# A change to a kernel

A Trainium2 kernel in raw Bass. Each change is traced through the code before it is run; then its result is given, and at the end why.

## The inputs

From the reference program:

~~~python
kernel_name = 'mk_perceiver_d2_seqx_r2_d7f2dc'
~~~

The reference program's inputs, by name, type and shape:

~~~text
x: float32 [1, 512, 512]
ctx_1024: float32 [1, 8192, 512]
mask_S2_ik0: int32 [8192]
L0_xattn_qkv_w: float32 [1536, 512]
L0_xattn_proj_w: float32 [512, 512]
L0_xattn_proj_b: float32 [512]
L0_attn_sin: float32 [2048, 32]
L0_attn_cos: float32 [2048, 32]
L0_attn_decay: float32 [16, 2, 1]
L0_attn_Wq: float32 [512, 512]
L0_attn_Wv: float32 [512, 512]
L0_attn_Wo: float32 [512, 512]
L0_attn_Wg: float32 [512, 512]
L0_attn_ln_g: float32 [512]
L0_attn_ln_b: float32 [512]
L0_ffn_w_gate: float32 [1536, 512]
L0_ffn_w_up: float32 [1536, 512]
L0_ffn_w_down: float32 [512, 1536]
L1_xattn_Wq: float32 [512, 512]
L1_xattn_Wkv: float32 [64, 512]
L1_xattn_Wc: float32 [512, 512]
L1_attn_W_in: float32 [2320, 512]
L1_attn_conv_w: float32 [1280, 4]
L1_attn_conv_b: float32 [1280]
L1_attn_dt_bias: float32 [16]
L1_attn_A_log: float32 [16]
L1_attn_D: float32 [16]
L1_attn_norm_w: float32 [1024]
L1_attn_W_out: float32 [512, 1024]
L1_ffn_w1: float32 [2048, 512]
L1_ffn_conv_w: float32 [2048, 1, 3]
L1_ffn_conv_b: float32 [2048]
L1_ffn_w2: float32 [512, 2048]
~~~

## The kernel

This version passes the check below. Parts that the changes do not touch are left out, as marked.

~~~python
from contextlib import ExitStack
import concourse.bass as bass
from concourse import mybir
F32 = mybir.dt.float32
F16 = mybir.dt.float16
BF16 = mybir.dt.bfloat16
I32 = mybir.dt.int32
U32 = mybir.dt.uint32
ALU = mybir.AluOpType
ACT = mybir.ActivationFunctionType
AX = mybir.AxisListType
RMAX = bass.bass_isa.ReduceOp.max
RADD = bass.bass_isa.ReduceOp.add
P = 128
D = 512
DT = D // P
N = 512
NT = N // P
M = 8192
MT = M // P
CH = 4
NCH = MT // CH
PAIRS = NCH // 2
# ... lines 24 to 28 left out
ATT_H = 16
DH = D // ATT_H
# ... lines 31 to 82 left out
def perceiver_kernel(nc, a, out):
    ctx = ExitStack()
    with ctx:
        def sb(name, shape, dt):
            return ctx.enter_context(nc.sbuf_tensor(name, shape, dt))
        def sem(name):
            return ctx.enter_context(nc.semaphore(name))
        X = sb("X", [P, NT, D], F32)
        XN = sb("XN", [P, NT, D], F32)
        XT = sb("XT", [P, DT, N], F32)
        IDENT = sb("IDENT", [P, P], F32)
        ONES = sb("ONES", [P, P], F32)
        MEANW = sb("MEANW", [P, P], F32)
        UPPER = sb("UPPER", [P, P], F32)
        IDENTB = sb("IDENTB", [P, P], BF16)
        FUTUREB = sb("FUTUREB", [P, P], BF16)
        ZROW = sb("ZROW", [1, D], F16)
        MASKI = sb("MASKI", [P, MT], I32)
# ... lines 101 to 107 stand in the diff
        STD = sb("STD", [P, NT], F32)
        RSTD = sb("RSTD", [P, NT], F32)
        COLS = sb("COLS", [P, 64], F32)
        SM = sb("SM", [P, 64], F32)
        arena = sb("arena", [P, 178 * 256], F32)
        PS = ctx.enter_context(nc.psum_tensor("PS", [P, 8, 512], F32))
        def view(at, shape, dt=F32):
            size = 2 if dt in (F16, BF16) else 4
            n = 1
            for s in shape:
                n *= s
            v = arena[:, at // 4:(at + n * size) // 4]
            if dt != F32:
                v = v.bitcast(dt)
            if len(shape) == 1:
                return v
            if len(shape) == 2:
                return v.rearrange("p (a b) -> p a b", a=shape[0])
            return v.rearrange("p (a b c) -> p a b c", a=shape[0], b=shape[1])
# ... lines 127 to 137 stand in the diff
        pool_marks = sem("pool_marks")
        w_in = {i: sem(f"w_in{i}") for i in (0, 1, 3, 4)}
# ... lines 140 to 156 left out
        def settle(eng):
            eng.sem_inc(settled, 1)
        def norm_tile(dve, stage, t):
            n = NT * stage + t + 1
            dve.bn_stats(STATS[:, t, :], X[:, t, :]).then_inc(ln_stats, 1)
# ... lines 162 to 164 left out
            dve.reciprocal(RSTD[:, t:t + 1], STD[:, t:t + 1]).then_inc(ln_rstd, 1)
# ... lines 166 to 168 left out
        def norm_act(act, stage):
            for t in range(NT):
                act.wait_ge(ln_var, NT * stage + t + 1)
                act.activation(STD[:, t:t + 1], MV[:, t, 1:2], ACT.Sqrt, bias=EPSC[:, 0:1]).then_inc(ln_std, 1)
        def add_tile(dve, stage, t, scale=None):
# ... lines 174 to 196 left out
        def transpose_x_act(act, stage):
            for c in range(DT):
                act.wait_ge(xt_psum, DT * stage + c + 1)
                act.copy(XT[:, c, :], PS[:, c, :]).then_inc(xt_ready, 1)
# ... lines 201 to 214 left out
        def split_x_act(act, stage):
            for c in range(DT):
                act.wait_ge(xt_psum, DT * stage + c + 1)
                act.copy(XT_HI[:, c, :], PS[:, c, :]).then_inc(xt_hi, 1)
        def split_x_dve(dve, before):
            for c in range(DT):
                dve.wait_ge(xt_hi, DT * before + c + 1)
                dve.tensor_tensor(XT_LO[:, c, :], PS[:, c, :], XT_HI[:, c, :], ALU.subtract).then_inc(xt_ready, 1)
        ST = view(0, [MT, N])
        CR = view(128 * K, [2, CH, 512])
        CHI = view(144 * K, [2, CH, 512], F16)
        CLO = view(152 * K, [2, CH, 512], F16)
        QHI = view(160 * K, [DT, N], F16)
        QLO = view(164 * K, [DT, N], F16)
        PHI = view(160 * K, [CH, N], F16)
# ... lines 230 to 236 stand in the diff
        PROJT = XN
        WVT = XT
        O = view(0, [NT, D])
        Z = view(8 * K, [DT, D])
        BIAS = view(16 * K, [D])
# ... lines 242 to 250 left out
        s0_scores = sem("s0_scores")
        s0_max = sem("s0_max")
        s0_copied = sem("s0_copied")
        s0_row = [sem("s0_row0"), sem("s0_row1")]
        s0_shift = sem("s0_shift")
        s0_exp = sem("s0_exp")
        s0_p_hi = sem("s0_p_hi")
        s0_p_lo = sem("s0_p_lo")
        s0_sum = sem("s0_sum")
# ... lines 260 to 266 stand in the diff
        ctxT = a["ctxT"]
        ctx_rows = a["ctx"].rearrange("(k j p) c -> k p j c", j=CH, p=P)
        BANKS = 8
        AHEAD_SPLIT = 2
        AHEAD_TILES = CH + 1
        AHEAD_BANK = BANKS
        def s0_sp(sp):
            for h in range(2):
# ... lines 275 to 278 left out
                if h == 0:
                    sp.dma_start(X[:, :, :], a["x"].rearrange("(t p) c -> p t c", p=P)).then_inc(x_in, 16)
            sp.dma_start(MASKI[:, :], a["mask"]).then_inc(small_in, 16)
            sp.wait_ge(pool_marks, POOL_MARK["s0_primed"])
            with sp.Fori(0, PAIRS) as i:
                for b in range(2):
                    sp.wait_ge(s0_hi, i * 2 + b + 1)
                    sp.wait_ge(s0_lo, i * 2 + b + 1)
                    sp.dma_start(CR[:, b], a["ctxT"][i * 2 + b]).then_inc(s0_chunk[b], 16)
            sp.dma_start(WVT[:, :, :], a["wvT0"].rearrange("(t p) c -> p t c", p=P)).then_inc(w_in[0], 16)
            sp.dma_start(PROJT[:, :, :], a["projT0"].rearrange("(t p) c -> p t c", p=P)).then_inc(w_in[0], 16)
            sp.wait_ge(s0_hi, NCH + AHEAD_SPLIT)
# ... lines 291 to 298 stand in the diff
            s1_loads(sp)
            s2_loads(sp)
        def setup_pool(pool, link):
            link(pool.memset(IDENT[:, :], 0.0))
            link(pool.affine_select(out=IDENT[:, :], in_=IDENT[:, :], compare_op=ALU.not_equal, fill=1.0,
# ... lines 304 to 311 left out
            link(pool.memset(MEANW[:, :], 1.0 / D))
            link(pool.memset(EPSC[:, :], EPS))
# ... lines 314 to 322 stand in the diff
            with pool.Fori(0, PAIRS) as i:
                for b in range(2):
                    c = i * 2 + b
                    pool.wait_ge(s0_chunk[b], i * 16 + 16)
                    pool.wait_ge(s0_scores, c * CH + 1)
                    settle(pool)
# ... lines 329 to 351 stand in the diff
                act.wait_ge(s0_wqk_psum, c + 1)
                act.copy(WQK[:, c, :], PS[:, 4 + c, :]).then_inc(s0_wqk, 1)
            transpose_x_act(act, 0)
# ... lines 355 to 377 stand in the diff
                if c:
                    add_round(act, c - 1)
            norm_act(act, 1)
        def s0_dve(dve, link):
# ... lines 382 to 384 left out
            dve.tensor_scalar(MASK[:, :], MASKI[:, :], 0.0, None, ALU.not_equal).then_inc(dve_marks, 1)
            for c in range(DT):
                dve.wait_ge(s0_q_hi, c + 1)
                dve.scalar_tensor_tensor(out=QLO[:, c, :], in0=PS[:, c, :], scalar=Q_SCALE, in1=QHI[:, c, :],
                                         op0=ALU.mult, op1=ALU.subtract).then_inc(s0_q_lo, 1)
            dve.memset(RUNMAX, -3.0e38).then_inc(s0_max, 1)
            with dve.Fori(0, PAIRS) as i:
# ... lines 392 to 421 stand in the diff
                dve.tensor_scalar(O[:, t, :], PS[:, t, :], COLS[:, t:t + 1], None, ALU.mult).then_inc(s0_o, 1)
            for p in range(4):
# ... lines 424 to 430 left out
        def s0_pe(pe):
# ... lines 432 to 449 left out
            with pe.Fori(0, PAIRS) as i:
                for b in range(2):
                    c = i * 2 + b
                    pe.wait_ge(s0_hi, c + 1 + AHEAD_SPLIT)
                    pe.wait_ge(s0_lo, c + 1 + AHEAD_SPLIT)
# ... lines 455 to 460 stand in the diff
                            pe.matmul(bank, CHI[:, b, e, cols], QHI[:, e, :], start=(e == 0), stop=False)
                            pe.matmul(bank, CHI[:, b, e, cols], QLO[:, e, :], start=False, stop=False)
                            ins = pe.matmul(bank, CLO[:, b, e, cols], QHI[:, e, :], start=False,
# ... lines 464 to 477 stand in the diff
                            cols = slice(t * P, (t + 1) * P)
                            pe.matmul(PS[:, t, :], PHI[:, j, cols], CHI[:, b, j, :], start=False, stop=False)
                            pe.matmul(PS[:, t, :], PHI[:, j, cols], CLO[:, b, j, :], start=False, stop=False)
                            ins = pe.matmul(PS[:, t, :], PLO[:, j, cols], CHI[:, b, j, :], start=False, stop=False)
                        ins.then_inc(s0_pv, 1)
            for t in range(NT):
                ins = pe.matmul(PS[:, t, :], ZROW[:, 0:P], ZROW[:, :], start=False, stop=True)
            ins.then_inc(pe_marks, 1)
            pe.wait_ge(s0_sum, MT + 1)
            for t in range(NT):
                ins = pe.matmul(PS[:, 4, t:t + 1], PSUMS[:, t * P:(t + 1) * P], ONES[:, 0:1], start=True, stop=True)
            ins.then_inc(pe_marks, 1)
# ... lines 490 to 526 left out
        def s1_pool(pool, link):
            scale_pieces(pool, 0, 9)
            pool.wait_ge(s1_abs, 8)
            pool.partition_all_reduce(COLS[:, 56:64], COLS[:, 48:56], P, RADD).then_inc(pool_marks, 1)
        def s1_act(act, link):
# ... lines 532 to 535 left out
            for e in range(DT):
                for r in (2 * e, 2 * e + 1):
                    act.wait_ge(raw_in[r % 2], 16 * (r // 2 + 1))
                    act.activation(WABS[:, r % 2, :], WABS[:, r % 2, :], ACT.Abs,
                                   accum_out=COLS[:, 48 + r:49 + r]).then_inc(s1_abs, 1)
# ... lines 541 to 551 left out
            act.wait_ge(pe_marks, PE_MARK["s1_var"])
            act.activation(RSTDB, PS[:, 5, :], ACT.Sqrt, bias=EPSC[:, 0:1]).then_inc(act_marks, 1)
            norm_act(act, 2)
        def s1_dve(dve, link):
            requantise(dve, link, 4)
            dve.wait_ge(w_in[1], 7 * 16)
            for e in range(DT):
                dve.wait_ge(s1_proj, 3 * e + 1)
                dve.tensor_tensor_scan(STATE[:, e, :], LAM[:, e:e + 1].to_broadcast([P, N]), PS[:, (3 * e) % 8, :],
                                       0.0, ALU.mult, ALU.add).then_inc(s1_state, 1)
# ... lines 562 to 567 left out
            dve.wait_ge(pe_marks, PE_MARK["s1_mean"])
            for e in range(DT):
                dve.tensor_tensor(Y[:, e, :], Y[:, e, :], PS[:, 4, :], ALU.subtract).then_inc(s1_cent, 1)
            dve.wait_ge(act_marks, ACT_MARK["s1_std"])
            dve.reciprocal(RSTDB, RSTDB).then_inc(dve_marks, 1)
# ... lines 573 to 750 left out
        def s2_dve(dve, link):
# ... lines 752 to 764 left out
            dve.tensor_reduce(AM[:, 0:1], TILE_MAG[:, 0, 0:NT], AX.X, ALU.max).then_inc(s2_mag, 1)
            scale_of(0)
            link(dve.tensor_scalar(XN[:, :, :], XN[:, :, :], RC[:, 0:1], ROUND, ALU.mult, ALU.add))
            for t in range(NT):
                dve.tensor_scalar(XN[:, t, :], XN[:, t, :], ROUND, SC[:, 0:1], ALU.subtract, ALU.mult).then_inc(ln_xn, 1)
# ... lines 770 to 779 left out
            dve.tensor_reduce(AM[:, 1:2], TILE_MAG[:, 0, :], AX.X, ALU.max).then_inc(s2_mag, 1)
# ... lines 781 to 798 left out
            dve.tensor_reduce(AM[:, 2:3], TILE_MAG[:, 0, 0:SLICES], AX.X, ALU.max).then_inc(s2_mag, 1)
# ... lines 800 to 803 left out
            dve.tensor_reduce(AM[:, 3:4], TILE_MAG[:, 1, :], AX.X, ALU.max).then_inc(s2_mag, 1)
# ... lines 805 to 813 left out
            dve.tensor_reduce(AM[:, 4:5], TILE_MAG[:, 1, 0:SLICES], AX.X, ALU.max).then_inc(s2_mag, 1)
# ... lines 815 to 854 left out
        WV1 = view(96 * K, [DT, P])
        WC1 = view(98 * K, [DT, D])
        CR3 = view(106 * K, [2, CH, 512])
        CHI3 = view(122 * K, [2, CH, 512], F16)
# ... lines 859 to 866 stand in the diff
        IDX8 = view(171 * K, [2, NT, 8], U32)
        TOPV = view(172 * K, [NCH, NT])
        TOPI = view(172 * K + 512, [NCH, NT])
        FROM_END = view(173 * K, [NCH, NT], I32)
# ... lines 871 to 892 stand in the diff
        s3_tern = sem("s3_tern")
        s3_win = [sem("s3_win0"), sem("s3_win1")]
# ... lines 895 to 897 left out
        s3_piece = sem("s3_piece")
# ... lines 899 to 905 stand in the diff
        s3_scores = sem("s3_scores")
# ... lines 907 to 909 left out
        s3_memt_psum = sem("s3_memt_psum")
# ... lines 911 to 923 stand in the diff
            sp.dma_start(WQ1, a["Wq1T"].rearrange("(t p) c -> p t c", p=P)).then_inc(w_in[3], 16)
            sp.dma_start(WK1, a["Wk1T"].rearrange("(t p) c -> p t c", p=P)).then_inc(w_in[3], 16)
            sp.dma_start(WV1, a["Wv1T"].rearrange("(t p) c -> p t c", p=P)).then_inc(w_in[3], 16)
            sp.dma_start(WC1, a["Wc1T"].rearrange("(t p) c -> p t c", p=P)).then_inc(w_in[3], 16)
            sp.wait_ge(pool_marks, POOL_MARK["s3_primed"])
            sp.wait_ge(s2_up_psum, F0T)
            with sp.Fori(0, PAIRS) as i:
# ... lines 931 to 935 left out
                for b in range(2):
                    sp.wait_ge(s3_win_lo, i * 2 + b + 1)
# ... lines 938 to 952 stand in the diff
            pool.sem_inc(s3_clip, 1)
            pool.sem_inc(s3_win_lo, 2)
            pool.sem_inc(s3_scores, AHEAD_TILES)
            pool.sem_inc(s3_idx, AHEAD_BANK)
            pool.sem_inc(pool_marks, 1)
            pool.wait_ge(s2_up_psum, F0T)
            with pool.Fori(0, PAIRS) as i:
                for b in range(2):
# ... lines 961 to 963 left out
                    settle(pool)
                    pool.tensor_scalar(CHI3[:, b], CR3[:, b], 1.0, 0.0, ALU.mult, ALU.add).then_inc(s3_hi, 1)
                    pool.wait_ge(s3_hi, c + 1 + AHEAD_SPLIT)
                    pool.tensor_tensor(CLO3[:, b], CR3[:, b], CHI3[:, b], ALU.subtract).then_inc(s3_lo, 1)
                    pool.wait_ge(s3_win_hi, c + 1)
# ... lines 969 to 993 stand in the diff
                    act.wait_ge(s3_win[b], i * 16 + 16)
                    act.activation(WINRAW[b], WINRAW[b], ACT.Copy, scale=W_UP).then_inc(s3_win_up, 1)
                    act.wait_ge(s3_win_up, c + 1)
                    act.activation(WINH[:, c, :], WINRAW[b], ACT.Copy).then_inc(s3_win_hi, 1)
# ... lines 998 to 1018 stand in the diff
                dve.wait_ge(s3_q_hi, e + 1)
                dve.tensor_tensor(QLO3[:, e, :], PS[:, 4 + e, :], QHI3[:, e, :], ALU.subtract).then_inc(s3_q_lo, 1)
            with dve.Fori(0, PAIRS) as i:
                for b in range(2):
                    c = i * 2 + b
                    for t in range(NT):
                        dve.wait_ge(s3_scores, c * CH + t + 1 + AHEAD_TILES)
# ... lines 1026 to 1032 left out
                    dve.wait_ge(s3_idx, c * CH + CH + AHEAD_BANK)
                    dve.tensor_copy(TOPI[:, c, :], IDX8[:, b, :, 0])
                dve.wait_ge(s3_piece, i * 16 + 16)
                dve.tensor_scalar(TMID, TRAW, W_RECIP[:, bass.ds(i, 1)], 1.0, ALU.mult, ALU.min).then_inc(s3_clip, 1)
                dve.wait_ge(s3_clip, i + 2)
                dve.tensor_scalar(TMID, TMID, -1.0, ROUND, ALU.max, ALU.add).then_inc(s3_whole, 1)
                dve.wait_ge(s3_whole, i + 1)
                dve.tensor_scalar(W12B[:, i, :], TMID, ROUND, None, ALU.subtract).then_inc(s3_tern, 1)
            dve.wait_ge(pool_marks, POOL_MARK["s3_iota"])
            link(dve.tensor_copy(FROM_ENDF, FROM_END))
            link(dve.tensor_reduce(BEST, TOPV.rearrange("p c t -> p t c"), AX.X, ALU.max))
            link(dve.tensor_tensor(TOPI, FROM_ENDF, TOPI, ALU.subtract))
            link(dve.tensor_tensor(TOPV, TOPV, BEST.unsqueeze(1).to_broadcast([P, NCH, NT]), ALU.is_equal))
            link(dve.tensor_tensor(TOPI, TOPI, TOPV, ALU.mult))
# ... lines 1047 to 1084 stand in the diff
        def s3_pe(pe):
            pe.wait_ge(w_in[3], 64)
            for e in range(DT):
                for c in range(DT):
                    if e == 0:
                        pe.wait_ge(xt_ready, DT * 3 + c + 1)
                    ins = pe.matmul(PS[:, 4 + e, :], WQ1[:, c, e * P:(e + 1) * P], XT[:, c, :],
# ... lines 1092 to 1097 stand in the diff
                    pe.wait_ge(s3_hi, c + 1 + AHEAD_SPLIT)
                    pe.wait_ge(s3_lo, c + 1 + AHEAD_SPLIT)
                    for t in range(NT):
                        pe.wait_ge(s3_idx, c * CH + t + 1)
                        bank = PS[:, b * CH + t, :]
# ... lines 1103 to 1109 left out
            pe.wait_ge(s3_idx, MT + AHEAD_BANK)
            keep_warm(pe, 7, 6)
            pe.wait_ge(s3_mem, 16 * NT)
            for c in range(DT):
                for t in range(NT):
                    ins = pe.transpose(PS[:, c, t * P:(t + 1) * P], MEM[:, t, c * P:(c + 1) * P], IDENT[:, :])
                ins.then_inc(s3_memt_psum, 1)
            pe.wait_ge(s3_memt, DT)
            for c in range(DT):
                ins = pe.matmul(PS[:, 4, :], WK1[:, c, :], MEMT[:, c, :], start=(c == 0), stop=(c == DT - 1))
# ... lines 1120 to 1180 stand in the diff
                    ins = pe.matmul(PS[:, 4 + t, :], ATTT[:, c, t * P:(t + 1) * P], WC1[:, c, :],
                                    start=(c == 0), stop=(c == DT - 1))
# ... lines 1183 to 1217 left out
        NLA = view(SMALL + 2304, [NT, SSM_H])
# ... lines 1219 to 1254 left out
        def s4_pool(pool, link):
            pool.wait_ge(x_done, NT * 4)
            pool.memset(XBC[:, :, 0:3], 0.0).then_inc(pool_marks, 1)
            pool.wait_ge(act_marks, ACT_MARK["s4_ela"])
# ... lines 1259 to 1284 left out
        def s4_act(act, link):
# ... lines 1286 to 1305 left out
            for q in range(NT):
                if q:
                    act.wait_ge(s4_intra, q)
                for h in range(SSM_H):
                    act.wait_ge(s4_decay_psum, (SSM_H * q + h) // 4 + 1)
                    ins = act.activation(DECAY[:, h, :], PS[:, 4 + h // 4, (h % 4) * P:(h % 4 + 1) * P], ACT.Exp,
                                         bias=NLA[:, q, h:h + 1])
# ... lines 1313 to 1406 left out
        def s4_pe(pe):
# ... lines 1408 to 1424 left out
            for g in range(2 * NT):
# ... lines 1426 to 1428 left out
                rows, cols = slice(t * P, (t + 1) * P), slice(half * 512, (half + 1) * 512)
# ... lines 1430 to 1486 left out
            for t in range(NT):
                for c in range(IT):
                    rows = slice(t * P, (t + 1) * P)
# ... lines 1490 to 1504 left out
        FCB = view(1 * K, [F1T])
# ... lines 1506 to 1542 left out
        def s5_act(act, link):
# ... lines 1544 to 1548 left out
            for g in range(F1T + 2):
                if g < F1T:
                    act.wait_ge(s5_h, g + 1)
                    act.activation(CO[:, g, :], HT[:, g, 0:N], ACT.Identity, scale=FCW[:, g, 0:1],
                                   bias=FCB[:, g:g + 1]).then_inc(s5_tap0, 1)
# ... lines 1554 to 1687 left out
~~~

## The check

Each version is built for the chip and then run in the instruction-level simulator with its race detector on. The run must end, and the outputs must be finite and agree with the reference within bounds. A version can fail by a data race, a semaphore race, a deadlock, NaN or inf, wrong values, a read of memory that it has not written, or a refusal by the build. The simulator fills memory that was never written with NaN and refuses most reads of bytes that still belong to an earlier tile.

## Change 1, to the kernel above

~~~diff
--- before.py
+++ after.py
@@ -101,7 +101,6 @@
         MASK = sb("MASK", [P, MT], F32)
         W_RECIP = sb("W_RECIP", [P, 8], F32)
         W_MEAN = sb("W_MEAN", [P, 2], F32)
-        MASKC = sb("MASKC", [P, 2, CH], F32)
         EPSC = sb("EPSC", [P, 1], F32)
         STATS = sb("STATS", [P, NT, 6], F32)
         MV = sb("MV", [P, NT, 2], F32)
@@ -127,11 +126,11 @@
         K = 1024
         def marks(*names):
             return {name: n + 1 for n, name in enumerate(names)}
-        PE_MARK = marks("s0_close", "s0_den", "s1_mean", "s1_var", "s4_dt_psum", "s4_sums", "s5_row_psum", "s5_mag_psum", "s5_scale_psum")
-        DVE_MARK = marks("s0_mask", "s1_rstd", "w_scale", "s3_memidx", "s4_dtb", "s4_dta", "s4_sums_read", "s4_la", "s5_xinv", "s5_row", "s5_scale",
+        PE_MARK = marks("s0_turned", "s0_spread", "s0_close", "s0_den", "s1_mean", "s1_var", "s4_dt_psum", "s4_sums", "s5_row_psum", "s5_mag_psum", "s5_scale_psum")
+        DVE_MARK = marks("s0_mask", "s0_colmax", "s1_rstd", "w_scale", "s3_memidx", "s4_dtb", "s4_dta", "s4_sums_read", "s4_la", "s5_xinv", "s5_row", "s5_scale",
                           "s5_out_scale")
-        ACT_MARK = marks("s1_std", "s3_mks_hi", "s4_softplus", "s4_ela", "s4_rms")
-        POOL_MARK = marks("s0_primed", "const_ready", "s1_wall", "s3_primed", "s3_iota", "s3_ones", "s4_pad", "s4_wout", "s5_pad")
+        ACT_MARK = marks("s1_std", "s4_softplus", "s4_ela", "s4_rms")
+        POOL_MARK = marks("s0_primed", "const_ready", "s1_wall", "s3_primed", "s3_iota", "s4_pad", "s4_wout", "s5_pad")
         pe_marks = sem("pe_marks")
         dve_marks = sem("dve_marks")
         act_marks = sem("act_marks")
@@ -230,7 +229,8 @@
         PLO = view(172 * K, [CH, N], F16)
         PSUMS = view(164 * K, [N])
         RUNMAX = view(168 * K, [N])
-        COLMAX = view(170 * K, [N])
+        COLMAX = COLS[:, 4:4 + NT]
+        SPREAD = PS[:, 6, :]
         WQ = view(0, [DT, D])
         WK = view(8 * K, [DT, D])
         WQK = view(16 * K, [DT, D])
@@ -260,7 +260,6 @@
         s0_c_hi = sem("s0_c_hi")
         s0_c_lo = sem("s0_c_lo")
         s0_pv = sem("s0_pv")
-        s0_maskc = sem("s0_maskc")
         s0_o = sem("s0_o")
         s0_z_psum = sem("s0_z_psum")
         s0_z = sem("s0_z")
@@ -291,8 +290,8 @@
             sp.wait_ge(s0_lo, NCH + AHEAD_SPLIT)
             with sp.Fori(0, PAIRS) as i:
                 for b in range(2):
-                    sp.wait_ge(s0_c_hi, (i * 2 + b) * CH + 1)
-                    sp.wait_ge(s0_c_lo, (i * 2 + b) * CH + 1)
+                    sp.wait_ge(s0_c_hi, i * 2 + b + 1)
+                    sp.wait_ge(s0_c_lo, i * 2 + b + 1)
                     sp.dma_start(CR[:, b], ctx_rows[i * 2 + b]).then_inc(s0_row[b], 16)
             sp.wait_ge(pe_marks, PE_MARK["s0_close"])
             sp.dma_start(BIAS, a["projb0"].partition_broadcast(P)).then_inc(small_in, 16)
@@ -314,9 +313,12 @@
             link(pool.memset(ZROW[:, :], 0.0))
             pool.sem_inc(s0_hi, AHEAD_SPLIT)
             pool.sem_inc(s0_lo, AHEAD_SPLIT)
-            for s in (s0_scores, s0_c_hi, s0_c_lo, s0_pv):
+            for s in (s0_c_hi, s0_c_lo):
+                pool.sem_inc(s, AHEAD_SPLIT)
+            for s in (s0_scores, s0_pv):
                 pool.sem_inc(s, AHEAD_TILES)
-            pool.sem_inc(s0_copied, AHEAD_BANK)
+            for s in (s0_copied, s0_max):
+                pool.sem_inc(s, AHEAD_BANK)
             pool.sem_inc(pool_marks, 1)
             pool.sem_inc(pool_marks, 1)
         def s0_pool(pool, link):
@@ -329,23 +331,12 @@
                     pool.tensor_scalar(CHI[:, b], CR[:, b], 1.0, 0.0, ALU.mult, ALU.add).then_inc(s0_hi, 1)
                     pool.wait_ge(s0_hi, c + 1 + AHEAD_SPLIT)
                     pool.tensor_tensor(CLO[:, b], CR[:, b], CHI[:, b], ALU.subtract).then_inc(s0_lo, 1)
-            pool.wait_ge(s0_max, MT + 1)
-            link(pool.partition_all_reduce(COLMAX, RUNMAX, P, RMAX))
-            pool.wait_ge(s0_copied, MT + AHEAD_BANK)
-            pool.wait_ge(dve_marks, DVE_MARK["s0_mask"])
             with pool.Fori(0, PAIRS) as i:
                 for b in range(2):
                     c = i * 2 + b
-                    for j in range(CH):
-                        pool.tensor_tensor(ST[:, c * CH + j, :], ST[:, c * CH + j, :], COLMAX,
-                                           ALU.subtract).then_inc(s0_shift, 1)
-                        if j == 0:
-                            pool.wait_ge(s0_row[b], i * 16 + 16)
-                            pool.wait_ge(s0_maskc, c + 1)
-                            pool.wait_ge(s0_pv, c * CH + 1)
-                            settle(pool)
-                        pool.tensor_scalar(CHI[:, b, j, :], CR[:, b, j, :], MASKC[:, b, j:j + 1], 0.0,
-                                           ALU.mult, ALU.add).then_inc(s0_c_hi, 1)
+                    pool.wait_ge(s0_c_hi, c + 1 + AHEAD_SPLIT)
+                    settle(pool)
+                    pool.tensor_tensor(CLO[:, b], CR[:, b], CHI[:, b], ALU.subtract).then_inc(s0_c_lo, 1)
         def s0_act(act, link):
             norm_act(act, 0)
             for c in range(DT):
@@ -355,23 +346,40 @@
             for c in range(DT):
                 act.wait_ge(s0_q_psum, c + 1)
                 act.activation(QHI[:, c, :], PS[:, c, :], ACT.Copy, scale=Q_SCALE).then_inc(s0_q_hi, 1)
-            with act.Fori(0, PAIRS) as i:
+            def s0_take(c, b):
+                for j in range(CH):
+                    k = c * CH + j
+                    act.wait_ge(s0_scores, k + 1 + AHEAD_TILES)
+                    act.activation(ST[:, k, :], PS[:, b * CH + j, :], ACT.Copy).then_inc(s0_copied, 1)
+            def s0_row_hi(c, b, landed):
+                act.wait_ge(s0_row[b], landed)
+                act.wait_ge(s0_pv, (c - 1) * CH + AHEAD_TILES)
+                act.activation(CHI[:, b], CR[:, b], ACT.Copy).then_inc(s0_c_hi, 1)
+            def s0_weights(c):
+                for j in range(CH):
+                    k = c * CH + j
+                    act.wait_ge(s0_shift, k + 1)
+                    act.activation(ST[:, k, :], ST[:, k, :], ACT.Exp).then_inc(s0_exp, 1)
+                    act.wait_ge(s0_exp, k + 1)
+                    act.wait_ge(s0_pv, k + 2)
+                    settle(act)
+                    act.activation(PHI[:, j, :], ST[:, k, :], ACT.Copy, scale=MASK[:, bass.ds(k, 1)]).then_inc(s0_p_hi, 1)
+            with act.Fori(0, PAIRS - 1) as i:
                 for b in range(2):
-                    for j in range(CH):
-                        k = (i * 2 + b) * CH + j
-                        act.wait_ge(s0_scores, k + 1 + AHEAD_TILES)
-                        act.activation(ST[:, k, :], PS[:, b * CH + j, :], ACT.Copy).then_inc(s0_copied, 1)
-            with act.Fori(0, PAIRS) as i:
+                    s0_take(i * 2 + b, b)
+            s0_take(NCH - 2, 0)
+            act.wait_ge(s0_row[0], 16)
+            act.activation(CHI[:, 0], CR[:, 0], ACT.Copy).then_inc(s0_c_hi, 1)
+            s0_take(NCH - 1, 1)
+            act.wait_ge(s0_row[1], 16)
+            act.activation(CHI[:, 1], CR[:, 1], ACT.Copy).then_inc(s0_c_hi, 1)
+            act.wait_ge(dve_marks, DVE_MARK["s0_mask"])
+            with act.Fori(0, PAIRS - 1) as i:
                 for b in range(2):
-                    c = i * 2 + b
-                    for j in range(CH):
-                        k = c * CH + j
-                        act.wait_ge(s0_shift, k + 1)
-                        act.activation(ST[:, k, :], ST[:, k, :], ACT.Exp).then_inc(s0_exp, 1)
-                        act.wait_ge(s0_exp, k + 1)
-                        act.wait_ge(s0_pv, k + 2)
-                        settle(act)
-                        act.copy(PHI[:, j, :], ST[:, k, :]).then_inc(s0_p_hi, 1)
+                    s0_weights(i * 2 + b)
+                    s0_row_hi(i * 2 + b + 2, b, i * 16 + 32)
+            s0_weights(NCH - 2)
+            s0_weights(NCH - 1)
             for c in range(DT):
                 act.wait_ge(s0_z_psum, c + 1)
                 act.copy(Z[:, c, :], PS[:, c, :]).then_inc(s0_z, 1)
@@ -392,30 +400,36 @@
                 for b in range(2):
                     for j in range(CH):
                         k = (i * 2 + b) * CH + j
-                        dve.wait_ge(s0_copied, k + 1 + AHEAD_BANK)
-                        dve.wait_ge(s0_max, k + 1)
-                        dve.tensor_tensor(RUNMAX, ST[:, k, :], RUNMAX, ALU.max).then_inc(s0_max, 1)
-            dve.wait_ge(dve_marks, DVE_MARK["s0_mask"])
+                        dve.wait_ge(s0_scores, k + 1 + AHEAD_TILES)
+                        dve.wait_ge(s0_max, k + 1 + AHEAD_BANK)
+                        settle(dve)
+                        dve.tensor_tensor(RUNMAX, PS[:, b * CH + j, :], RUNMAX, ALU.max).then_inc(s0_max, 1)
+            dve.wait_ge(pe_marks, PE_MARK["s0_turned"])
+            dve.tensor_reduce(COLMAX, PS[:, 5, :].rearrange("p (t c) -> p t c", t=NT), AX.X,
+                              ALU.max).then_inc(dve_marks, 1)
             dve.memset(PSUMS, 0.0).then_inc(s0_sum, 1)
-            with dve.Fori(0, PAIRS) as i:
+            dve.wait_ge(pe_marks, PE_MARK["s0_spread"])
+            def s0_shift_tile(k):
+                dve.tensor_tensor(ST[:, k, :], ST[:, k, :], SPREAD, ALU.subtract).then_inc(s0_shift, 1)
+            def s0_chunk_low(c, ahead):
+                for j in range(CH):
+                    k = c * CH + j
+                    if ahead:
+                        s0_shift_tile(k + CH)
+                    dve.wait_ge(s0_p_hi, k + 1)
+                    dve.wait_ge(s0_pv, k + 2)
+                    settle(dve)
+                    dve.scalar_tensor_tensor(out=PLO[:, j, :], in0=ST[:, k, :], scalar=MASK[:, bass.ds(k, 1)],
+                                             in1=PHI[:, j, :], op0=ALU.mult, op1=ALU.subtract).then_inc(s0_p_lo, 1)
+                    dve.wait_ge(s0_sum, k + 1)
+                    dve.tensor_tensor(PSUMS, PSUMS, ST[:, k, :], ALU.add).then_inc(s0_sum, 1)
+            for j in range(CH):
+                s0_shift_tile(j)
+            with dve.Fori(0, PAIRS - 1) as i:
                 for b in range(2):
-                    c = i * 2 + b
-                    dve.wait_ge(s0_c_lo, c * CH + 1)
-                    dve.tensor_copy(MASKC[:, b, :], MASK[:, bass.ds(c * CH, CH)]).then_inc(s0_maskc, 1)
-                    dve.wait_ge(s0_maskc, c + 1)
-                    dve.wait_ge(s0_pv, c * CH + 1)
-                    for j in range(CH):
-                        k = c * CH + j
-                        dve.wait_ge(s0_c_hi, k + 1 + AHEAD_TILES)
-                        dve.scalar_tensor_tensor(out=CLO[:, b, j, :], in0=CR[:, b, j, :],
-                                                 scalar=MASKC[:, b, j:j + 1], in1=CHI[:, b, j, :],
-                                                 op0=ALU.mult, op1=ALU.subtract).then_inc(s0_c_lo, 1)
-                        dve.wait_ge(s0_p_hi, k + 1)
-                        dve.wait_ge(s0_pv, k + 2)
-                        dve.tensor_tensor(PLO[:, j, :], ST[:, k, :], PHI[:, j, :],
-                                          ALU.subtract).then_inc(s0_p_lo, 1)
-                        dve.wait_ge(s0_sum, k + 1)
-                        dve.tensor_tensor(PSUMS, PSUMS, ST[:, k, :], ALU.add).then_inc(s0_sum, 1)
+                    s0_chunk_low(i * 2 + b, True)
+            s0_chunk_low(NCH - 2, True)
+            s0_chunk_low(NCH - 1, False)
             dve.wait_ge(pe_marks, PE_MARK["s0_den"])
             link(dve.reciprocal(COLS[:, 0:NT], PS[:, 4, 0:NT]))
             for t in range(NT):
@@ -455,6 +469,7 @@
                     for j in range(CH):
                         k = c * CH + j
                         pe.wait_ge(s0_copied, k + 1)
+                        pe.wait_ge(s0_max, k + 2)
                         bank = PS[:, b * CH + j, :]
                         cols = slice(j * P, (j + 1) * P)
                         for e in range(DT):
@@ -464,14 +479,24 @@
                                             stop=(e == DT - 1))
                         ins.then_inc(s0_scores, 1)
             pe.wait_ge(s0_copied, MT + AHEAD_BANK)
+            pe.wait_ge(s0_max, MT + 1 + AHEAD_BANK)
+            for t in range(NT):
+                ins = pe.transpose(PS[:, 5, t * P:(t + 1) * P], RUNMAX[:, t * P:(t + 1) * P], IDENT[:, :])
+            ins.then_inc(pe_marks, 1)
             for t in range(NT):
                 pe.matmul(PS[:, t, :], ZROW[:, 0:P], ZROW[:, :], start=True, stop=False)
+            pe.wait_ge(dve_marks, DVE_MARK["s0_colmax"])
+            for t in range(NT):
+                ins = pe.matmul(SPREAD[:, t * P:(t + 1) * P], COLMAX[:, t:t + 1].to_broadcast([P, P]), IDENT[:, :],
+                                start=True, stop=True)
+            ins.then_inc(pe_marks, 1)
             with pe.Fori(0, PAIRS) as i:
                 for b in range(2):
                     for j in range(CH):
                         k = (i * 2 + b) * CH + j
-                        pe.wait_ge(s0_c_hi, k + 1 + AHEAD_TILES)
-                        pe.wait_ge(s0_c_lo, k + 1 + AHEAD_TILES)
+                        if j == 0:
+                            pe.wait_ge(s0_c_hi, i * 2 + b + 1 + AHEAD_SPLIT)
+                            pe.wait_ge(s0_c_lo, i * 2 + b + 1 + AHEAD_SPLIT)
                         pe.wait_ge(s0_p_hi, k + 1)
                         pe.wait_ge(s0_p_lo, k + 1)
                         for t in range(NT):
@@ -859,8 +884,7 @@
         CLO3 = view(130 * K, [2, CH, 512], F16)
         QHI3 = view(138 * K, [DT, N], F16)
         QLO3 = view(142 * K, [DT, N], F16)
-        QST = view(37 * K, [ATT_H, N], F16)
-        SHIFT = view(146 * K, [DT, 2, N], F16)
+        QS = view(146 * K, [DT, N])
         TRAW = view(154 * K, [2048])
         TMID = view(162 * K, [2048])
         TOP8 = view(170 * K, [2, NT, 8])
@@ -871,22 +895,19 @@
         FROM_ENDF = view(173 * K + 512, [NCH, NT])
         BEST = view(174 * K, [NT])
         MEMIDX = view(174 * K + 64, [NT], U32)
-        NMAX = view(174 * K + 512, [DT, NT, 4])
-        MEM = view(154 * K, [NT, D])
-        MEMT = view(162 * K, [DT, N])
-        MKS = view(170 * K, [N], F16)
-        MVAL = view(171 * K, [NT, DH])
-        PT = view(106 * K, [16, N])
+        NMAX = view(174 * K + 512, [NT * ATT_H])
+        RS3 = view(175 * K, [NT * ATT_H])
+        MEM = view(106 * K, [NT, D])
+        MEMT = view(114 * K, [DT, N])
+        MKT = view(122 * K, [N])
+        MVAL = view(124 * K, [NT, DH])
+        PB = view(126 * K, [6, N])
         ATTT = view(138 * K, [DT, N])
-        DEN = view(154 * K, [N])
+        PTB = view(154 * K, [2, NT, N])
         WINH = view(0, [4 * DT, QP], F16)
         WINL = view(18 * K + 512, [4 * DT, QP], F16)
         WINRAW = [XN[:, 2 * b:2 * b + 2, :].rearrange("p a b -> p (a b)")[:, 0:QP] for b in range(2)]
         UNITS = NT * ATT_H
-        GROUPS = DT
-        PAIRS_G = 2 * NT
-        ENTRIES = GROUPS * (PAIRS_G + 1)
-        MSHIFT = 64.0
         LAG = 4
         s3_clip = sem("s3_clip")
         s3_whole = sem("s3_whole")
@@ -899,7 +920,7 @@
         s3_q_psum = sem("s3_q_psum")
         s3_q_hi = sem("s3_q_hi")
         s3_q_lo = sem("s3_q_lo")
-        s3_qst = sem("s3_qst")
+        s3_qs = sem("s3_qs")
         s3_chunk = [sem("s3_chunk0"), sem("s3_chunk1")]
         s3_hi = sem("s3_hi")
         s3_lo = sem("s3_lo")
@@ -911,13 +932,14 @@
         s3_memt = sem("s3_memt")
         s3_kv_psum = sem("s3_kv_psum")
         s3_kv = sem("s3_kv")
-        s3_entry = sem("s3_entry")
-        s3_taken = [sem("s3_taken_even"), sem("s3_taken_odd")]
-        s3_row_hi = sem("s3_row_hi")
         s3_logits = sem("s3_logits")
+        s3_nmax = sem("s3_nmax")
         s3_p = sem("s3_p")
+        s3_pt_psum = sem("s3_pt_psum")
+        s3_pt = [sem("s3_pt_even"), sem("s3_pt_odd")]
         s3_pv = sem("s3_pv")
-        s3_den = sem("s3_den")
+        s3_rs = sem("s3_rs")
+        s3_pn = sem("s3_pn")
         s3_attt = sem("s3_attt")
         def s3_sp(sp):
             sp.wait_ge(s2_w, PIECES)
@@ -938,15 +960,7 @@
                     sp.dma_start(WINRAW[b], a["WinT"][i * 2 + b]).then_inc(s3_win[b], 16)
                 sp.wait_ge(s3_clip, i + 1)
                 sp.dma_start(TRAW, a["w12"][i]).then_inc(s3_piece, 16)
-            for g in range(GROUPS):
-                e = shift_entry(g)
-                sp.wait_ge(s3_taken[e % 2], e // 2 + 1)
-                for r in range(2):
-                    sp.dma_start(QST[96 + r:97 + r, 4 * g:4 * g + 4, :], SHIFT[0:4, g, r, :]).then_inc(s3_qst, 16)
-            sp.wait_ge(s3_logits, UNITS)
             s4_loads(sp)
-        def shift_entry(g):
-            return g * (PAIRS_G + 1) + PAIRS_G
         def s3_pool(pool, link):
             pool.sem_inc(s3_hi, AHEAD_SPLIT)
             pool.sem_inc(s3_lo, AHEAD_SPLIT)
@@ -969,25 +983,22 @@
                     pool.tensor_tensor(WINL[:, c, :], WINRAW[b], WINH[:, c, :], ALU.subtract).then_inc(s3_win_lo, 1)
             pool.wait_ge(x_done, NT * 3)
             pool.iota(FROM_END, pattern=[[-CH * P, NCH], [0, NT]], base=M, channel_multiplier=0).then_inc(pool_marks, 1)
-            pool.wait_ge(s3_tern, 8)
-            pool.wait_ge(pool_marks, POOL_MARK["s3_iota"])
-            pool.memset(MKS[96:98, :], MSHIFT).then_inc(pool_marks, 1)
             pool.wait_ge(dve_marks, DVE_MARK["s3_memidx"])
             for t in range(NT):
                 pool.indirect_dma_start(out=MEM[:, t, :], out_offset=None, in_=a["ctx"],
                                         in_offset=bass.IndirectOffsetOnAxis(ap=MEMIDX[:, t:t + 1], axis=0)
                                         ).then_inc(s3_mem, 16)
+            for u in range(UNITS):
+                pool.wait_ge(s3_rs, u + 1)
+                pool.tensor_scalar(PB[:, u % 6, :], PB[:, u % 6, :], RS3[:, u:u + 1], 1.0,
+                                   ALU.mult, ALU.mult).then_inc(s3_pn, 1)
         def s3_act(act, link):
             transpose_x_act(act, 3)
             for e in range(DT):
                 act.wait_ge(s3_q_psum, e + 1)
                 act.copy(QHI3[:, e, :], PS[:, 4 + e, :]).then_inc(s3_q_hi, 1)
-            act.wait_ge(s3_q_hi, DT)
-            act.wait_ge(s3_q_lo, DT)
-            stacked = QST.rearrange("p (g j) n -> p j g n", j=4)
-            for r, part in enumerate((QHI3, QLO3, QHI3)):
-                for j in range(4):
-                    act.dma_start(stacked[r * DH:(r + 1) * DH, j], part[j * DH:(j + 1) * DH, :, :]).then_inc(s3_qst, 16)
+                act.wait_ge(s3_q_lo, e + 1)
+                act.activation(QS[:, e, :], PS[:, 4 + e, :], ACT.Copy, scale=float(DH) ** -0.5).then_inc(s3_qs, 1)
             with act.Fori(0, PAIRS) as i:
                 for b in range(2):
                     c = i * 2 + b
@@ -998,21 +1009,28 @@
             for c in range(DT):
                 act.wait_ge(s3_memt_psum, c + 1)
                 act.copy(MEMT[:, c, :], PS[:, c, :]).then_inc(s3_memt, 1)
-            act.wait_ge(s3_kv_psum, 1)
-            act.activation(MKS[0:96, :], PS[0:96, 4, :], ACT.Copy, scale=float(DH) ** -0.5).then_inc(act_marks, 1)
-            def shift_hi(g):
-                e = shift_entry(g)
-                act.wait_ge(s3_entry, e + 1)
-                act.activation(SHIFT[0:4, g, 0, :], PS[0:4, 2 * (e % 2), :], ACT.Copy,
-                               scale=1.0 / MSHIFT).then_inc(s3_row_hi, 1)
-            shift_hi(0)
-            for n in range(UNITS):
-                act.wait_ge(s3_logits, n + 1)
-                if n >= 16:
-                    act.wait_ge(s3_pv, n // 4 - 3)
-                act.activation(PT[:, n % 16, :], PS[:, 4 + n % 2, :], ACT.Exp).then_inc(s3_p, 1)
-                if n % 16 == 10 and n // 16 < GROUPS - 1:
-                    shift_hi(n // 16 + 1)
+            def turn(u):
+                h, t = u // NT, u % NT
+                act.wait_ge(s3_pt_psum, u + 1)
+                if h >= 2:
+                    act.wait_ge(s3_pv, h - 1)
+                act.copy(PTB[:, h % 2, :, t * P:(t + 1) * P],
+                         PS[:, 4 + u % 2, :].rearrange("p (m l) -> p m l", m=NT)).then_inc(s3_pt[1], 1)
+            for u in range(UNITS + LAG):
+                if u < UNITS:
+                    act.wait_ge(s3_nmax, u + 1)
+                    if u >= 6:
+                        act.wait_ge(s3_pt_psum, u - 5)
+                    act.activation(PB[:, u % 6, :], PS[:, u % 4, :], ACT.Exp, bias=NMAX[:, u:u + 1],
+                                   accum_out=RS3[:, u:u + 1]).then_inc(s3_p, 1)
+                if u >= LAG and (u - LAG) % 2:
+                    turn(u - LAG)
+                if u >= LAG + 3 and (u - LAG - 3) % 16 == 15:
+                    g = (u - LAG - 3) // 16
+                    act.wait_ge(s3_pv, 4 * (g + 1))
+                    act.copy(ATTT[:, g, :], PS[:, 6 + g % 2, :]).then_inc(s3_attt, 1)
+            act.wait_ge(s3_pv, ATT_H)
+            act.copy(ATTT[:, DT - 1, :], PS[:, 6 + (DT - 1) % 2, :]).then_inc(s3_attt, 1)
             norm_act(act, 4)
         def s3_dve(dve, link):
             for e in range(DT):
@@ -1047,38 +1065,25 @@
             link(dve.tensor_reduce(BEST, TOPI.rearrange("p c t -> p t c"), AX.X, ALU.max))
             dve.tensor_scalar(MEMIDX, BEST, -1.0, float(M), ALU.mult, ALU.add).then_inc(dve_marks, 1)
             dve.wait_ge(s3_kv_psum, 2)
-            dve.wait_ge(act_marks, ACT_MARK["s3_mks_hi"])
-            dve.scalar_tensor_tensor(out=MKS[64:96, :], in0=PS[64:96, 4, :], scalar=float(DH) ** -0.5,
-                                     in1=MKS[64:96, :], op0=ALU.mult, op1=ALU.subtract).then_inc(s3_kv, 1)
-            dve.tensor_copy(MVAL, PS[:, 5, 0:NT * DH].rearrange("p (a b) -> p a b", a=NT)).then_inc(s3_kv, 1)
-            def take_max(e):
-                g, i = e // (PAIRS_G + 1), e % (PAIRS_G + 1)
-                dve.wait_ge(s3_entry, e + 1)
-                bank = 2 * (e % 2)
-                dve.tensor_reduce(NMAX[:, g, i // 2, 2 * (i % 2):2 * (i % 2) + 2], PS[:, bank:bank + 2, :], AX.X, ALU.max,
-                                  negate=True).then_inc(s3_taken[e % 2], 1)
-            def shift_lo(g):
-                e = shift_entry(g)
-                dve.wait_ge(s3_row_hi, g + 1)
-                dve.scalar_tensor_tensor(out=SHIFT[0:4, g, 1, :], in0=PS[0:4, 2 * (e % 2), :], scalar=1.0 / MSHIFT,
-                                         in1=SHIFT[0:4, g, 0, :], op0=ALU.mult, op1=ALU.subtract
-                                         ).then_inc(s3_taken[e % 2], 1)
-            def weighted(g):
-                dve.wait_ge(s3_pv, 4 * g + 4)
-                dve.reciprocal(DEN, PS[:, 7, :]).then_inc(s3_den, 1)
-                dve.wait_ge(s3_den, g + 1)
-                dve.tensor_tensor(ATTT[:, g, :], PS[:, 6, :], DEN, ALU.mult).then_inc(s3_attt, 1)
-            for e in range(ENTRIES):
-                g, i = e // (PAIRS_G + 1), e % (PAIRS_G + 1)
-                if i < PAIRS_G:
-                    take_max(e)
-                    if g and i == 0:
-                        shift_lo(g - 1)
-                    if g >= 2 and i == 5:
-                        weighted(g - 2)
-            shift_lo(GROUPS - 1)
-            for g in range(GROUPS - 2, GROUPS):
-                weighted(g)
+            dve.tensor_copy(MKT, PS[:, 4, :]).then_inc(s3_kv, 1)
+            dve.tensor_copy(MVAL, PS[:, 5, :].rearrange("p (a b) -> p a b", a=NT)[:, :, 0:DH]).then_inc(s3_kv, 1)
+            def turn(u):
+                h, t = u // NT, u % NT
+                dve.wait_ge(s3_pt_psum, u + 1)
+                if h >= 2:
+                    dve.wait_ge(s3_pv, h - 1)
+                dve.tensor_copy(PTB[:, h % 2, :, t * P:(t + 1) * P],
+                                PS[:, 4 + u % 2, :].rearrange("p (m l) -> p m l", m=NT)).then_inc(s3_pt[0], 1)
+            for u in range(UNITS + LAG):
+                if u < UNITS:
+                    dve.wait_ge(s3_logits, u + 1)
+                    dve.tensor_reduce(NMAX[:, u:u + 1], PS[:, u % 4, :], AX.X, ALU.max,
+                                      negate=True).then_inc(s3_nmax, 1)
+                if 1 <= u <= UNITS:
+                    dve.wait_ge(s3_p, u)
+                    dve.reciprocal(RS3[:, u - 1:u], RS3[:, u - 1:u]).then_inc(s3_rs, 1)
+                if u >= LAG and (u - LAG) % 2 == 0:
+                    turn(u - LAG)
             for t in range(NT):
                 add_tile(dve, 3, t)
                 norm_tile(dve, 4, t).then_inc(ln_xn, 1)
@@ -1092,6 +1097,7 @@
                                     start=(c == 0), stop=(c == DT - 1))
                 ins.then_inc(s3_q_psum, 1)
             pe.wait_ge(s3_q_lo, DT)
+            pe.wait_ge(s3_qs, DT)
             with pe.Fori(0, PAIRS) as i:
                 for b in range(2):
                     c = i * 2 + b
@@ -1120,61 +1126,41 @@
             ins.then_inc(s3_kv_psum, 1)
             for t in range(NT):
                 for c in range(DT):
-                    ins = pe.matmul(PS[:, 5, t * DH:(t + 1) * DH], MEMT[:, c, t * P:(t + 1) * P], WV1[:, c, 0:DH],
+                    ins = pe.matmul(PS[:, 5, t * P:(t + 1) * P], MEMT[:, c, t * P:(t + 1) * P], WV1[:, c, :],
                                     start=(c == 0), stop=(c == DT - 1))
             ins.then_inc(s3_kv_psum, 1)
             pe.wait_ge(s3_kv, 2)
-            pe.wait_ge(s3_qst, 12 * 16)
-            pe.wait_ge(pool_marks, POOL_MARK["s3_ones"])
-            def entry(e):
-                g, i = e // (PAIRS_G + 1), e % (PAIRS_G + 1)
-                bank = 2 * (e % 2)
-                if e >= 2:
-                    pe.wait_ge(s3_taken[e % 2], e // 2)
-                if i < PAIRS_G:
-                    t, pair = i // 2, i % 2
-                    for k in range(2):
-                        h = 4 * g + 2 * pair + k
-                        ins = pe.matmul(PS[:, bank + k, :], QST[0:96, h, t * P:(t + 1) * P], MKS[0:96, :],
-                                        start=True, stop=True)
-                else:
-                    pe.wait_ge(s3_taken[(e - 1) % 2], (e - 1) // 2 + 1)
-                    for t in range(NT):
-                        ins = pe.matmul(PS[0:4, bank, t * P:(t + 1) * P], NMAX[:, g, t, :], IDENT[:, :],
-                                        start=True, stop=True)
-                ins.then_inc(s3_entry, 1)
-            def shifted(n):
-                g, m, j = n // 16, (n // 4) % 4, n % 4
-                if n % 16 == 0:
-                    pe.wait_ge(s3_qst, 12 * 16 + 32 * (g + 1))
-                if n >= 2:
-                    pe.wait_ge(s3_p, n - 1)
-                pe.matmul(PS[:, 4 + n % 2, :], MKS[0:98, m * P:(m + 1) * P], QST[0:98, 4 * g + j, :],
+            def logits(u):
+                h, t = u // NT, u % NT
+                rows = slice(DH * (h % 4), DH * (h % 4) + DH)
+                if u >= 4:
+                    pe.wait_ge(s3_p, u - 3)
+                pe.matmul(PS[:, u % 4, :], QS[rows, h // 4, t * P:(t + 1) * P], MKT[rows, :],
                           start=True, stop=True).then_inc(s3_logits, 1)
-            def weigh(b):
-                g, m = b // 4, b % 4
-                pe.wait_ge(s3_p, 4 * b + 4)
-                if m == 0 and g:
-                    pe.wait_ge(s3_attt, g)
-                for bank in (6, 7):
-                    for j in range(4):
-                        left = MVAL[:, m, :] if bank == 6 else ONES[:, 0:DH]
-                        ins = pe.matmul(PS[DH * j:DH * (j + 1), bank, :], left, PT[:, (4 * b + j) % 16, :],
-                                        start=(m == 0), stop=(m == NT - 1))
+            def turn(u):
+                pe.wait_ge(s3_pn, u + 1)
+                if u >= 2:
+                    pe.wait_ge(s3_pt[u % 2], u // 2)
+                for m in range(NT):
+                    ins = pe.transpose(PS[:, 4 + u % 2, m * P:(m + 1) * P], PB[:, u % 6, m * P:(m + 1) * P],
+                                       IDENT[:, :])
+                ins.then_inc(s3_pt_psum, 1)
+            def weigh(h):
+                pe.wait_ge(s3_pt[0], 2 * h + 2)
+                pe.wait_ge(s3_pt[1], 2 * h + 2)
+                if h >= 8:
+                    pe.wait_ge(s3_attt, h // 4 - 1)
+                for m in range(NT):
+                    ins = pe.matmul(PS[DH * (h % 4):DH * (h % 4) + DH, 6 + (h // 4) % 2, :], MVAL[:, m, :],
+                                    PTB[:, h % 2, m, :], start=(m == 0), stop=(m == NT - 1))
                 ins.then_inc(s3_pv, 1)
-            first = PAIRS_G + 1 + 4
-            steps = (0, 2, 4, 6, 9, 10, 12, 14, 15)
-            for e in range(first):
-                entry(e)
-            for n in range(UNITS + LAG):
-                if n < UNITS:
-                    shifted(n)
-                    if n % 16 in steps:
-                        e = first + 9 * (n // 16) + steps.index(n % 16)
-                        if e < ENTRIES:
-                            entry(e)
-                if n >= LAG and (n - LAG) % 4 == 3:
-                    weigh((n - LAG) // 4)
+            for u in range(UNITS + LAG + 2):
+                if u < UNITS:
+                    logits(u)
+                if LAG <= u < UNITS + LAG:
+                    turn(u - LAG)
+                if u >= LAG + 2 and (u - LAG - 2) % NT == NT - 1:
+                    weigh((u - LAG - 2) // NT)
             pe.wait_ge(s3_attt, DT)
             for t in range(NT):
                 for c in range(DT):
~~~

### Trace

1. Hunks in order.
 - MASKC is dropped and the marks are renumbered. COLMAX moves to COLS[:, 4:8], and SPREAD is PSUM bank 6.
 - s0_maskc goes. SP row loads wait on per-chunk s0_c_hi and s0_c_lo. Priming becomes 2 for c_hi/c_lo, 5 for scores/pv, 8 for copied and max.
 - Pool loses the column max, shift and masked split, and keeps CLO. ACT takes CHI and the masked PHI.
 - DVE takes its max from PSUM, then COLMAX, the shift and the masked PLO.
 - PE waits on s0_max, transposes RUNMAX into bank 5 and spreads COLMAX into bank 6.
 - Stage 3 drops QST, SHIFT, MKS, PT and DEN. It gains QS, MKT, PB, PTB, RS3, new semaphores and a unit loop of 64.
 - SP no longer waits on s3_logits before `s4_loads`.

2. Marks. PE raises turned, spread, close, den in that order, matching 1 to 4. DVE raises mask, then colmax, matching 1 and 2. The printed s3 ACT raises no mark and s3 Pool raises one for iota, so each removed name loses its increment too.

3. s0_max counts. Pool adds 8, the RUNMAX memset adds 1 and each max adds 1. DVE for tile k waits k+9, meaning priming, memset and k maxes. PE for tile k waits k+2. For k=0 that is 2, covered by priming. For k=8 it is 10, which is max 0. For k=63 it is 65, which is max 55. Each bank is therefore free of DVE before reuse, and `pe.wait_ge(s0_copied, k + 1)` does the same for ACT. Order between the priming and the memset depends on left-out lines.

4. How do ACT and DVE share a score bank? ACT does `act.wait_ge(s0_scores, k + 1 + AHEAD_TILES)` and reads `PS[:, b * CH + j, :]`. DVE does `dve.wait_ge(s0_scores, k + 1 + AHEAD_TILES)`, then `dve.wait_ge(s0_max, k + 1 + AHEAD_BANK)`, and reads the same expression. For k=0 both wait for s0_scores 6 on bank 0, and DVE's other wait is met by priming and memset. For k=20 both wait for 26 on bank 4. DVE's extra wait concerns only max 19, its own work. For k=63 both wait for 69 on bank 7. The replaced wait was `dve.wait_ge(s0_copied, k + 1 + AHEAD_BANK)`, with the read taken from ST. Nothing printed now orders the two reads of a bank, and both become ready on one PE increment. The Trainium skill's PSUM page says two different engines on the same bank and quadrant collide even when both only read, with wrong data returned. Both reads span all 128 partitions. This is an unordered bank conflict from the first tile.

5. Is that pairing guarded elsewhere? In s3 the new QS read of bank 4+e has `act.wait_ge(s3_q_lo, e + 1)`, putting it after DVE's read of the same bank, though no data passes between them. The s0 pair has no such line.

6. Column max values. The transpose puts latents on partitions, and the reduce over c gives COLMAX[latent, t]. The matmul of the broadcast column with IDENT gives out[m, n] = COLMAX[n, t], the needed row. Four start matmuls write disjoint columns of bank 6 and nothing accumulates later. Bank 5 is read only after s0_turned.

7. Row chunks. Chunk 0: ACT writes CHI[:, 0] after s0_take(14), so all chunk-14 score matmuls are done. The row DMA followed s0_lo 18, so Pool's old reads are done too. Chunk 2 waits landed 32 and s0_pv (2-1)*4+5 = 9, which is tiles 0 to 3 done. Chunk 15 waits landed 6*16+32 = 128, the eighth load. SP waits 16 for chunk 15, meaning chunk 13 is split. Pool's CLO follows ACT through c_hi, so CLO reuse is ordered as well.

8. Weights. PHI and PLO slot j for tile k wait s0_pv k+2 = 5+(k-4)+1, so tile k-4 is consumed. DVE shifts tile k+4 before waiting on p_hi for k, and ACT has four shifted tiles at the start, so no cycle forms. DVE reads MASK after s0_p_hi, which ACT raises only after its s0_mask wait. The weights are masked and the sum, as before, is not. PSUMS over QLO is cleared after s0_turned, when the scores are finished.

9. s3 space. QS is 146 to 154K, MEM 106 to 114K, MEMT 114 to 122K, MKT 122 to 124K, and MVAL starts at 124K. PB is 126 to 138K, ATTT 138 to 146K, PTB 154 to 170K. NMAX ends at 174K+768 and RS3 at 175K+256. MEM waits for the index, itself after all scores, so CR3 is dead. PTB follows TRAW and TMID, whose last readers precede NMAX on DVE.

10. s3 units. Unit 4 reuses bank 0 after s3_p 1. PB slot 0 at u=6 waits pt_psum 1. Transpose 2 waits s3_pt[0] at 1. PTB for h=2 waits s3_pv 1. At u=63, logits waits s3_p 60. weigh(15) falls at step 69, the last of 70, needing 32 even and 32 odd turns, and both are produced. weigh(8) waits s3_attt 1, raised at ACT step 22 well before PE step 41. Even turns use bank 4 on DVE and odd ones bank 5 on ACT, and exp on a bank follows its reduce through s3_nmax. The lags produce no cycle.

11. Replicated rows of WK1 up to 127 and the targets of `s4_loads` rest on left-out lines. The dropped SP wait leaves with QST, but the new ordering cannot be judged from the print.

12. Weighing. Counts, values and the s3 pipeline hold in the printed lines. The one fault found is step 4, present at every score tile. Whether the detector reports a read beside a read is less certain than the conflict itself. The forecast is a PSUM bank conflict between ACT's copy and DVE's max.

Verdict before the run: it fails with a data race (chance of passing: 42 in 100).

### Result

The version failed with a data race.

~~~text
PsumBankConflict: PSUM bank conflict (core 0): DVE READ(PS) and the earlier Activation READ(PS) both use PSUM bank 0, partitions 0-31, and nothing orders them: the earlier instruction is Activation instruction #17 and engine DVE is only synchronized with Activation instructions through #16.
Prior Instruction I-821 : ACT Activation out=[dt.float32@arena_set:R[Activation_tmp_819][[45568, 128], [1, 512]]] in=[dt.float32@PS_set:[[4096, 128], [1, 512]], 0, 1, 0] func=ActivationFunctionType.Copy  update:S[s0_copied]++1
Current Instruction I-2181 : DVE TensorTensor out=[dt.float32@arena_set+43008:[[45568, 128], [1, 512]]] in=[dt.float32@PS_set:[[4096, 128], [1, 512]], dt.float32@arena_set+43008:[[45568, 128], [1, 512]]] op=AluOpType.max  update:S[s0_max]++1
~~~

## Trying a fix

Step 4 found this fault. In the message the earlier Activation READ is the s0_take copy out of bank 0, and the DVE READ is the s0_max maximum. DVE knows Activation only through #16, while the copy is #17. The repair puts each maximum after the copy of its own tile.

~~~diff
--- before.py
+++ after.py
@@ -401,5 +401,5 @@
                     for j in range(CH):
                         k = (i * 2 + b) * CH + j
-                        dve.wait_ge(s0_scores, k + 1 + AHEAD_TILES)
+                        dve.wait_ge(s0_copied, k + 1 + AHEAD_BANK)
                         dve.wait_ge(s0_max, k + 1 + AHEAD_BANK)
                         settle(dve)
~~~

Priming gives s0_copied 8 and each copy adds 1, so k + 9 means copy k is finished, and with it the scores of tile k. PE still waits for the maximum before it reuses the bank, so the next copy there also follows it. ACT's copies never wait for a maximum, so no cycle forms. The remaining risk is a fault hidden behind this one, mainly in s4_loads, which lost its s3_logits wait and whose targets are left out. Chance of passing: 82 in 100.

The patched version passed the check.

The run confirms that ordering each maximum after its own tile's copy clears the conflict, and that nothing else fails the check; the patched version was not run on a chip. The patch cures the fault and gives up the overlap of ACT's copy with DVE's maximum on one tile. The forecast's "never wait for a maximum" holds of direct waits: through PE's `pe.wait_ge(s0_max, k + 2)`, copy 8 follows maximum 0. That link runs from an earlier tile, so it closes no cycle.

## Why change 1 failed

The deciding rule is on the Trainium skill's PSUM page: two engines on one bank and quadrant must be ordered, even for two reads. The earlier kernel took the maximum from ST behind `dve.wait_ge(s0_copied, k + 1 + AHEAD_BANK)`, so the maximum did not touch the score bank at all. On a chip, reads that overlap raise `PSUM_COLLISION` and mostly return wrong data.

The trace in hindsight. The forecast was right, and step 4 decided it. The message settles step 12's doubt whether a read beside a read is reported. Step 1 is loose where it says that Pool keeps CLO: that holds for the score pass, but in the row pass DVE computed CLO before the change, and Pool takes it over. The counts in step 3 hold and the repair rests on them: PE's `s0_max` wait keeps a bank until DVE's maximum is done. Steps 3 and 11 left points on unseen lines: the order of priming and memset, the WK1 rows and the targets of `s4_loads`. The patched version keeps those parts and passes, which settles them for the simulator only.

To carry over. When a change moves an operand from an SBUF copy to the PSUM bank it was copied from, check that some wait still orders the two engines' reads, although no data dependence between them needs it any more: two engines reading one bank and quadrant still need an order.
